# A change to a kernel

A Trainium2 kernel in raw Bass. Each change is traced through the code before it is run; then its result is given, and at the end why.

## The inputs

The reference program's inputs, by name, type and shape:

~~~text
x: float32 [12500, 256]
src: int32 [200000]
dst: int32 [200000]
L0_gnn_W: float32 [256, 512]
L0_gnn_b: float32 [256]
L0_ffn_router_w: float32 [8, 256]
L0_ffn_w1: float32 [8, 256, 256]
L0_ffn_b1: float32 [8, 256]
L0_ffn_w2: float32 [8, 256, 256]
L0_ffn_b2: float32 [8, 256]
~~~

## The kernel

This version passes the check below. Parts that the changes do not touch are left out, as marked.

~~~python
import concourse.bass as bass
from concourse import mybir
from concourse.alu_op_type import AluOpType as ALU
from contextlib import ExitStack
P = 128
N = 12500
D = 256
E = 8
EDGES = 200000
T = (N + P - 1) // P
TAIL = N - (T - 1) * P
NP = T * P
CH = 125
NCH = EDGES // CH
GC = 32
NG = NCH // GC
BITS = 7
EXP0 = 16
POW0 = 4 * 6 + 1
KEPT = 70
LATE = 4
ND = NG // 2
LAG = 2
IB = ND - LAG
PA = ND + 1
WD = 8
ONE8 = 0x38
KP, KR = 100, 4
H1, H2 = 7, 14
TP = H1 * H2
assert TP >= T
KEY = 16384
B = 7
NB = T // B
G = E * (E - 1) // 2
NT = (N + G * (P - 1)) // P
AHEAD = 4
NW = (NT + AHEAD - 1) // AHEAD
EBITS = 3
ROW = D + 4
PADID = NP - 1
DEPTH = 8
BLK = 9
PAIRS = T // 2
LBANK = [2, 3, 6, 7]
TBANK = [0, 1, 4, 5]
PBANK = [4, 5, 0, 1, 6, 7]
RG = 28
ROUTED = [(n, min(RG, T - n)) for n in range(0, T, RG)]
PIECES = [(n, B) for n in range(0, T - B, B)] + [(91, 4), (95, 3)]
TURNED = [(n, t, min(2, first + more - t)) for n, (first, more) in enumerate(PIECES) for t in range(first, first + more, 2)]
OB = 7
SCALE = 64.0
EPS = 1e-5
def gathered(n):
    return 16 * sum(PIECES[k][1] for k in range(n % 2, n + 1, 2))
def turned(t):
    return sum(at < t for _, at, _ in TURNED)
class Count:
    def __init__(self, eng, sem):
        self.eng, self.sem, self.base, self.n = eng, sem, 0, 0
    def start(self, base):
        self.base, self.n = base, 0
    def done(self, instruction):
        instruction.then_inc(self.sem, 1)
        self.n += 1
    def settle(self):
        self.eng.wait_ge(self.sem, self.base + self.n)
def gnn_moe(nc, x, src_cols, edge_rows, wg, bg, rw, w1, b1, w2, b2, out):
    f32, f16, bf16, i32, u16, u8, f8 = (mybir.dt.float32, mybir.dt.float16, mybir.dt.bfloat16, mybir.dt.int32, mybir.dt.uint16,
                               mybir.dt.uint8, mybir.dt.float8e4)
    ACT = mybir.ActivationFunctionType
    AX = mybir.AxisListType
    ds = bass.ds
    SIZE = {f32: 4, i32: 4, f16: 2, bf16: 2, u16: 2}
    agg_rows = nc.dram_tensor("agg_rows", [NP + P, D], f32).ap()
    tok_rows = nc.dram_tensor("tok_rows", [NP, ROW], f32).ap()
    key_rows = nc.dram_tensor("key_rows", [NCH, 2 * CH], i32).ap()
    ctx = ExitStack()
    with ctx:
        def sb(name, shape, dt):
            return ctx.enter_context(nc.sbuf_tensor(name, shape, dt))
        def sem(name):
            return ctx.enter_context(nc.semaphore(name))
# ... lines 85 to 129 left out
        arena = sb("arena", [P, arena_bytes], u8)
        class Arena:
            def __init__(self, base, size):
                self.at, self.base, self.size = 0, base, size
            def take(self, shape, dt):
                n = SIZE[dt]
                for s in shape[1:]:
                    n *= s
                a = self.base[0:shape[0], self.at:self.at + n].bitcast(dt)
                self.at += (n + 31) // 32 * 32
                assert self.at <= self.size, self.at
                names = "abcdef"[:len(shape) - 1]
                if len(names) > 1:
                    a = a.rearrange(f"p ({' '.join(names)}) -> p {' '.join(names)}",
                                    **{k: s for k, s in zip(names, shape[1:])})
                return a
        xs = Arena(big, T * D * 4).take([P, T, D], f32)
        one = Arena(arena, arena_bytes)
        block_of = one.take([CH, NCH], u16)
        word_of = one.take([CH, NCH], u16)
        byte_of = one.take([CH, NCH], u16)
        hi1 = one.take([CH, NCH], u16)
        hi2 = one.take([CH, NCH], u16)
        prep = Arena(arena, arena_bytes)
        prep.at = one.at
        src_rows = prep.take([P, NCH], i32)
        srcs = src_rows[0:CH, :].bitcast(u16).rearrange("p (n q) -> p n q", q=2)[:, :, 0]
        node = prep.take([CH, NCH], u16)
        part = prep.take([CH, NCH], u16)
        odd = prep.take([CH, NCH], u16)
        oh_lo = one.take([CH, 2 * GC, WD, WD], u16)
        oh_lo8 = oh_lo.rearrange("p c a w -> p (c a w)").bitcast(f8).rearrange("p (c n) -> p c n", n=P)
        oh_word = one.take([CH, 2 * GC, WD], bf16)
        oh_block = one.take([CH, 2 * GC, WD, 2], bf16)
        oh_hi = one.take([CH, GC, TP, 2], bf16)
        oh_1 = one.take([CH, GC, H1, 2], bf16)
        oh_2 = one.take([CH, GC, H2, 2], bf16)
        weigh = one.take([CH, GC, H1, 2], bf16)
        iota = one.take([P, P, 2], bf16)
        digit = one.take([CH, 2, 3, 2 * GC, 2], u16)
        iota8 = one.take([P, WD], bf16)
        xn = one.take([P, 2, 2, D], f32)
        rowh = one.take([P, 2, 2 * D], f16)
        rowl = one.take([P, 2, 2 * D], f16)
        xh = one.take([P, 2, 2 * D], f16)
        xl = one.take([P, 2, 2 * D], f16)
        pb = one.take([P, 2, 2 * D], f32)
        wst = one.take([P, 2, 2 * D], f32)
        wgf = wst.rearrange("p k d -> p (k d)")
        onesh = one.take([P, P], f16)
        brow = one.take([P, D], f16)
        bpart = xn[0:1, 0, :, :].rearrange("p a d -> p (a d)").bitcast(f16)[:, 0:3 * D].rearrange("p (n d) -> p n d", d=D)
        brest = pb[0:1, 0, 0:D]
        late = Arena(big, T * D * 4)
        late.at = KEPT * D * 4
# ... lines 185 to 210 left out
        part_i = three.take([G, 2, T], i32)
        base = three.take([64, T], bf16)
        gcol = three.take([G, 4], f32)
        gcol_i = three.take([G, 2], i32)
# ... lines 215 to 237 left out
        bank = [ctx.enter_context(nc.psum_tensor(f"bank{i}", [P, 512], f32)) for i in range(8)]
# ... lines 239 to 242 left out
        s_wst = [sem("s_wst0"), sem("s_wst1")]
        w_prep = sem("w_prep")
        zeroed, iota_ready, consts_ready = sem("zeroed"), sem("iota_ready"), sem("consts_ready")
        pool_done, vec_done, act_done = sem("pool_done"), sem("vec_done"), sem("act_done")
        self_taken = sem("self_taken")
        std_ready, ln_ready, var_ready = sem("std_ready"), sem("ln_ready"), sem("var_ready")
        onehots_ready, onehots_used = sem("onehots_ready"), sem("onehots_used")
        xn_ready, xt_ready, xh_ready, xl_ready = sem("xn_ready"), sem("xt_ready"), sem("xh_ready"), sem("xl_ready")
        rowh_ready, rowl_ready, w_high = sem("rowh_ready"), sem("rowl_ready"), sem("w_high")
        g_ready, self_added, agg_copied = sem("g_ready"), sem("self_added"), sem("agg_copied")
        brow_zeroed, bparts_ready, s_brows = sem("brow_zeroed"), sem("bparts_ready"), sem("s_brows")
        agg_stored = [sem("agg_stored0"), sem("agg_stored1")]
        s_brow = sem("s_brow")
        cid_ready, scaled = sem("cid_ready"), sem("scaled")
        tables_ready, linear_high = sem("tables_ready"), sem("linear_high")
        groups_begun, digits_ready, digits_used = sem("groups_begun"), sem("digits_ready"), sem("digits_used")
        er_full = [sem("er_full0"), sem("er_full1")]
        er_used, gat_ready = sem("er_used"), sem("gat_ready")
        consts3_ready = sem("consts3_ready")
        s_b2, b2_scaled = sem("s_b2"), sem("b2_scaled")
        pg_full = [sem("pg_full0"), sem("pg_full1")]
        pg_used = sem("pg_used")
        t_ready, tt_ready, ttc_ready, lg_ready = sem("t_ready"), sem("tt_ready"), sem("ttc_ready"), sem("lg_ready")
        ttl_ready, rw_ready = sem("ttl_ready"), sem("rw_ready")
        rows_stored = [sem("rows_stored0"), sem("rows_stored1")]
        m2_ready, lexp_ready = sem("m2_ready"), sem("lexp_ready")
        meta_ready, meta_stored = sem("meta_ready"), sem("meta_stored")
        hot_ready, counts_ready, nt_ready, start_ready = (sem("hot_ready"), sem("counts_ready"), sem("nt_ready"),
                                                          sem("start_ready"))
        ends_ready, spread_ready, place_ready, tabp_ready, tab_ready = (
            sem("ends_ready"), sem("spread_ready"), sem("place_ready"), sem("tabp_ready"), sem("tab_ready"))
# ... lines 274 to 286 left out
        def key_part(rows, q):
            return rows[q * KP * KR:(q + 1) * KP * KR, :].rearrange("(p r) c -> p (r c)", r=KR)
        def tokens(a, t, n):
            return a[ds(t * P, n * P), :].rearrange("(s p) d -> p s d", p=P)
        def tile(i, u, d):
            return i + (u + d) // DEPTH, (u + d) % DEPTH
        def wait_tile(eng, semaphore, i, u, more):
            count = i * DEPTH + (u + more)
            if not isinstance(count, int) or count > 0:
                eng.wait_ge(semaphore, count)
# ... lines 297 to 316 left out
        def word(eng, k):
            return eng.value_load(tab[0:1, ds(k, 1)])
        def load_experts(eng, known, i, u):
            k = u // AHEAD
            if u % AHEAD == 0 and u < NT:
                known[k] = word(eng, i * (DEPTH // AHEAD) + k)
        def experts_of(known, u):
            codes = known[u // AHEAD] >> (2 * EBITS * (u % AHEAD))
            return [codes & (E - 1), (codes >> EBITS) & (E - 1)]
        @block.sync
        def _(sp):
            def load_x(c):
                sp.dma_start(xs[:, c * x_chunk:(c + 1) * x_chunk, :], tokens(x, c * x_chunk, x_chunk)).then_inc(s_x[c], 16)
            def load_late(c):
                first = KEPT + c * LATE
                n = min(LATE, T - 1 - first)
                sp.dma_start(xs[:, first:first + n, :], tokens(x, first, n)).then_inc(s_late[c], 16)
                if first + n == T - 1:
                    sp.dma_start(xs[0:TAIL, T - 1, :], x[(T - 1) * P:N, :]).then_inc(s_late[c], 16)
            sp.dma_start(src_rows, src_cols).then_inc(s_src, 16)
            sp.wait_ge(s_src, 16)
            sp.dma_start(bgs[:, :], bg.rearrange("(a d) -> a d", a=1).broadcast_to([P, D])).then_inc(s_small, 16)
            load_x(0)
            sp.dma_start(wgf, wg).then_inc(s_wg, 16)
# ... lines 341 to 353 left out
            def load_weight(w, e, k):
                sp.dma_start(wst[:, k, :].rearrange("p (c f) -> p c f", c=2),
                             w[ds(e, 1), :, :].rearrange("e (c k) f -> k (e c) f", k=P)).then_inc(s_wst[k], 16)
            def store_agg(i, k):
                sp.wait_ge(agg_copied, i + 1)
                sp.dma_start(agg_rows[ds(2 * i * P, 2 * P), :].rearrange("(k p) d -> p k d", p=P),
                             pb[:, k, :].rearrange("p (k d) -> p k d", k=2)).then_inc(agg_stored[k], 16)
            def store_and_load(i, k, w, e):
                store_agg(i, k)
                sp.wait_ge(w_prep, i - IB)
                load_weight(w, e, k)
# ... lines 365 to 389 left out
            sp.dma_start(b2t.rearrange("p e d -> p (e d)"),
                         b2.rearrange("(a e) d -> a (e d)", a=1).broadcast_to([P, E * D])).then_inc(s_b2, 16)
            for n, (first, more) in enumerate(PIECES):
                sp.wait_ge(t_ready, first + more)
# ... lines 394 to 400 left out
        def _(pool):
            did = Count(pool, pool_done)
            gp = nc.gpsimd
            gp.iota(iota, [[1, P], [0, 2]], 0, 0, allow_small_or_imprecise_dtypes=True).then_inc(iota_ready, 1)
            gp.iota(iota8, [[1, WD]], 0, 0, allow_small_or_imprecise_dtypes=True).then_inc(iota_ready, 1)
            gp.memset(brow, 0.0).then_inc(brow_zeroed, 1)
            for j in range(GC):
# ... lines 408 to 412 left out
            did.done(gp.memset(minus1[:, :], -1.0))
            gp.iota(nid[:, :], [[P, T]], 0, 1, allow_small_or_imprecise_dtypes=True).then_inc(consts_ready, 1)
            did.done(gp.memset(ident[:, :], 0.0))
            did.done(gp.memset(identh[:, :], 0.0))
# ... lines 417 to 420 left out
            for m, v in ((ident, 1.0), (identh, 1.0), (nidenth, -1.0), (idents, SCALE)):
                gp.affine_select(out=m[:, :], in_=m[:, :], compare_op=ALU.not_equal, fill=v, base=0,
                                 pattern=[[-1, P]], channel_multiplier=1).then_inc(consts_ready, 1)
            gp.iota(kcode, [[KEY, CH]], KEY, 0).then_inc(consts3_ready, 1)
            def early_norm(p, k):
                of = ds(2 * p, 2)
                pool.wait_ge(std_ready, p + 1)
                first, rest = inv[:, 0, :], inv[:, 1, :]
                did.done(gp.tensor_tensor(first, stdb[:, k, :], minus1[:, :], ALU.pow))
                did.settle()
                did.done(gp.tensor_tensor(rest, stdb[:, k, :], first, ALU.mult))
                did.settle()
                did.done(gp.tensor_scalar(rest, rest, -1.0, 2.0, ALU.mult, ALU.add))
                did.settle()
                did.done(gp.tensor_tensor(rstd[:, of], first, rest, ALU.mult))
                did.settle()
                gp.tensor_tensor(nmr[:, of], negm[:, k, :], rstd[:, of], ALU.mult).then_inc(ln_ready, 1)
# ... lines 438 to 441 left out
            gp.memset(qr[0:32, :], float(P)).then_inc(consts3_ready, 1)
            gp.iota(iota2[:, :, :], [[1, P], [0, 2]], 0, 0, allow_small_or_imprecise_dtypes=True).then_inc(consts3_ready, 1)
            gp.iota(tval[:, :], [[1, T]], 0, 0, allow_small_or_imprecise_dtypes=True).then_inc(consts3_ready, 1)
            did.done(gp.memset(identg[:, :, :], 0.0))
            gp.iota(jrow[:, :], [[1, NT]], 0, 0, allow_small_or_imprecise_dtypes=True).then_inc(consts3_ready, 1)
            gp.iota(pone[:, :], [[1, 1]], 1, 1, allow_small_or_imprecise_dtypes=True).then_inc(consts3_ready, 1)
            did.done(gp.memset(steps[:, 0:1], 0.0))
            did.done(gp.memset(steps[:, 1:2], 1.0))
            gp.iota(rank, [[-1, E]], E, 0, allow_small_or_imprecise_dtypes=True).then_inc(consts3_ready, 1)
            did.settle()
            gp.affine_select(out=tri, in_=tri, compare_op=ALU.is_gt, fill=0.0, base=0,
                             pattern=[[1, P]], channel_multiplier=-1).then_inc(consts3_ready, 1)
            def low_rows(p, k):
                pool.wait_ge(rowh_ready, p + 1)
                gp.tensor_tensor(rowl[:, k, :], xn[:, k, :, :].rearrange("p a d -> p (a d)"), rowh[:, k, :],
                                 ALU.subtract).then_inc(rowl_ready, 1)
            early_norm(0, 0)
            pool.wait_ge(linear_high, 2)
            pool.wait_ge(s_small, 48)
            did.done(gp.tensor_scalar(brest, bgs[0:1, 0:D], SCALE, None, ALU.mult))
            did.settle()
# ... lines 463 to 466 left out
            gp.tensor_tensor(bpart[:, 2, :], brest, bpart[:, 1, :], ALU.subtract).then_inc(bparts_ready, 1)
            early_norm(1, 1)
            pool.wait_ge(s_wg, 16)
            did.done(gp.tensor_scalar(wgf, wgf, SCALE, None, ALU.mult))
            did.settle()
            gp.tensor_tensor(wgs[:, 1, :, :].rearrange("p a b -> p (a b)"), wgf,
                             wgs[:, 0, :, :].rearrange("p a b -> p (a b)"), ALU.subtract).then_inc(wgs_ready, 1)
            low_rows(0, 0)
            early_norm(2, 0)
            low_rows(1, 1)
            pool.wait_ge(s_edges, 64)
            for q in range(4):
                dst = keys[q].rearrange("p (r c) -> p r c", r=KR)[:, :, CH:2 * CH]
                last = gp.tensor_tensor(dst, dst, kcode[0:KP, :].unsqueeze(1).broadcast_to([KP, KR, CH]), ALU.add)
            last.then_inc(keys_ready, 1)
            early_norm(3, 1)
            low_rows(2, 0)
            for first in (0, 32):
                did.done(gp.affine_select(out=identg[:, :, :], in_=identg[:, :, :], compare_op=ALU.not_equal, fill=1.0,
                                          base=-first, pattern=[[-1, G], [0, 2]], channel_multiplier=1))
                did.settle()
            g = -1
            for a in range(E - 1):
                g += E - 1 - a
                change = float(a + 3 - E) if a < E - 2 else 0.0
                for r, v in ((0, 1.0 if a < E - 2 else 0.0), (1, change)):
                    did.done(gp.affine_select(out=steps[:, r:r + 1], in_=steps[:, r:r + 1], compare_op=ALU.not_equal,
                                              fill=v, base=-g, pattern=[[0, 1]], channel_multiplier=1))
                did.settle()
            pool.sem_inc(consts3_ready, 1)
            for p in range(4, PA):
                early_norm(p, p % 2)
                if p <= ND - 1:
                    low_rows(p - 1, (p - 1) % 2)
            pool.wait_ge(s_keys, 64)
            pool.wait_ge(cid_ready, 1)
            for b in range(NB):
                if b >= 2:
                    pool.wait_ge(er_used, b - 1)
                for s in range(B):
                    t = b * B + s
                    gp.indirect_dma_start(er[:, b % 2, s, :], None, key_rows,
                                          bass.IndirectOffsetOnAxis(cid[:, t:t + 1], 0)).then_inc(er_full[b % 2], 16)
            pool.wait_ge(agg_stored[0], 16 * (T // 4 + 1))
            pool.wait_ge(agg_stored[1], 16 * (T // 4))
            pool.wait_ge(s_brow, 16)
            for n, (first, more) in enumerate(PIECES):
                pool.wait_ge(gat_ready, (first + more - 1) // B + 1)
                if n >= 2:
                    pool.wait_ge(pg_used, n - 1)
                for s in range(more):
                    t = first + s
                    gp.indirect_dma_start(pg[:, n % 2, s, :], None, agg_rows,
                                          bass.IndirectOffsetOnAxis(gat[:, t:t + 1], 0)).then_inc(pg_full[n % 2], 16)
            def gather_tile(j):
                gp.indirect_dma_start(xg[:, j % DEPTH, :], None, tok_rows,
                                      bass.IndirectOffsetOnAxis(gidx[:, j:j + 1], 0)).then_inc(xg_full[j % DEPTH], 16)
            for k in range(2):
                pool.wait_ge(rows_stored[k], 16 * len(PIECES[k::2]))
            pool.wait_ge(gidx_ready, 1)
            pool.wait_ge(meta_stored, 16)
            for j in range(DEPTH):
                gather_tile(j)
            for j in range(NT):
                pool.wait_ge(o_ready, j + 1)
                gp.indirect_dma_start(out, bass.IndirectOffsetOnAxis(gidx[:, j:j + 1], 0), ob[:, j % DEPTH, :], None,
                                      bounds_check=N - 1, oob_is_err=False).then_inc(out_stored[j % DEPTH], 16)
# ... lines 534 to 536 left out
        def _(act):
            sc = nc.scalar
            def take_groups(d):
                act.wait_ge(onehots_used, 2 * d + 2)
                sums = bank[4][:, 0:2 * TP].bitcast(u16).rearrange("p (g t h) -> p g t h", g=2, h=2)
                for h in range(2):
                    g = 2 * d + h
                    last = sc.activation(vbuf[:, ds(g, 1), :].rearrange("p a t -> p (a t)"), sums[:, h, 0:T, 1], ACT.Copy,
                                         scale=pow2[:, ds(g, 1)].bitcast(f32))
                last.then_inc(scaled, 1)
# ... lines 547 to 549 left out
            def row(t):
                return xs[:, ds(t, 1), :].rearrange("p a d -> p (a d)")
            def sums(p, k):
                for h in range(2):
                    last = sc.activation(junk[h], row(2 * p + h), ACT.Identity, accum_out=sumb[:, k, h:h + 1])
                return last
            def means(k):
                adid.done(sc.activation(negm[:, k, :], sumb[:, k, :], ACT.Copy, scale=-1.0 / D))
            def squares(p, k):
                for h in range(2):
                    last = sc.activation(junk[2 + h], row(2 * p + h), ACT.Square, bias=negm[:, k, h:h + 1],
                                         accum_out=sqb[:, k, h:h + 1])
                return last
            def root(k):
                sc.activation(stdb[:, k, :], sqb[:, k, :], ACT.Sqrt, bias=eps[:, :], scale=1.0 / D).then_inc(std_ready, 1)
            def deviation(p, k):
                act.wait_ge(var_ready, p - PA + 1)
                sc.activation(stdb[:, k, :], mvb[:, k, :, 1], ACT.Sqrt, bias=eps[:, :]).then_inc(std_ready, 1)
            def take_self(i, k):
                sc.activation(xs[:, ds(2 * i, 2), :].rearrange("p a d -> p (a d)"), bank[2 + k][:, :], ACT.Copy,
                              scale=1.0 / SCALE).then_inc(self_taken, 1)
            def normalise(i, k):
                for h in range(2):
                    t = 2 * i + h
                    sc.activation(xn[:, k, h, :], xs[:, ds(t, 1), :].rearrange("p a d -> p (a d)"), ACT.Identity,
                                  bias=nmr[:, ds(t, 1)], scale=rstd[:, ds(t, 1)]).then_inc(xn_ready, 1)
            def take_high(i, k, first):
                act.wait_ge(xt_ready, i + 1)
                if not first:
                    act.wait_ge(g_ready, i - 1)
                sc.activation(xh[:, k, :], bank[k][:, :], ACT.Copy).then_inc(xh_ready, 1)
            def high_rows(i, k):
                act.wait_ge(xn_ready, 2 * i + 2)
                sc.activation(rowh[:, k, :], xn[:, k, :, :].rearrange("p a d -> p (a d)"), ACT.Copy).then_inc(rowh_ready, 1)
            def take_low(i, k, first):
                act.wait_ge(xt_ready, i + 1)
                if not first:
                    act.wait_ge(g_ready, i - 1)
                sc.activation(xl[:, k, :], bank[7][:, :], ACT.Copy).then_inc(xl_ready, 1)
            def take_products(i, k, first):
                act.wait_ge(g_ready, i + 1)
                if not first:
                    act.wait_ge(agg_stored[k], 8 * (i - k))
                sc.activation(pb[:, k, :], bank[5 + k][:, :], ACT.Copy, scale=1.0 / SCALE).then_inc(agg_copied, 1)
            def high_weight(m, k, ws, e):
                act.wait_ge(s_wst[k], 8 * (m - k) + 16)
                for c in range(2):
                    last = sc.activation(ws[0][c][:, ds(e, 1), :].rearrange("p e f -> p (e f)"),
                                         wst[:, k, c * D:(c + 1) * D], ACT.Copy, scale=SCALE)
                last.then_inc(w_high, 1)
            def take_digits(d, k):
                if not isinstance(d, int) or d >= 2:
                    act.wait_ge(digits_used, d - 1)
                for n, table in enumerate((word_of, byte_of, block_of)):
                    last = sc.activation(digit[:, k, n, :, :], table[:, ds(2 * GC * d, 2 * GC)].unsqueeze(2)
                                         .broadcast_to([CH, 2 * GC, 2]), ACT.Copy)
                last.then_inc(digits_ready, 1)
# ... lines 607 to 686 left out
            def copy_transposed(m):
                _, t, n = TURNED[m]
                act.wait_ge(tt_ready, t + n)
                if m >= 4:
                    act.wait_ge(lg_ready, m - 3)
                sc.activation(tTh[:, m % 4, 0:n * D], bank[TBANK[m % 4]][:, 0:n * D], ACT.Copy).then_inc(ttc_ready, 1)
            m = 0
            for n, (first, more) in enumerate(PIECES):
                if n == 2:
                    act.wait_ge(s_b2, 16)
                    flat = b2t.rearrange("p e d -> p (e d)")
                    sc.activation(flat, flat, ACT.Copy, scale=SCALE).then_inc(b2_scaled, 1)
                act.wait_ge(var_ready, T // 2 - PA + n + 1)
                sc.activation(std[:, first:first + more], mv[:, first:first + more, 1], ACT.Sqrt,
                              bias=eps[:, :]).then_inc(std_ready, 1)
# ... lines 702 to 726 left out
            def high_tokens(i, u):
                wait_tile(act, xd_ready, i, u, 1)
                wait_tile(act, h_ready, i, u, -3)
                sc.activation(xth[:, u % 4, :], bank[u % 2][:, 0:2 * P], ACT.Copy).then_inc(xth_ready, 1)
            def high_hidden(i, u):
                wait_tile(act, gelu_ready, i, u, 1)
                wait_tile(act, y_ready, i, u, -3)
                sc.activation(hh[:, u % 4, :], h32[:, u % 2, :], ACT.Copy).then_inc(hh_ready, 1)
            def gelu(i, u, e):
                wait_tile(act, h_ready, i, u, 1)
                wait_tile(act, hl_ready, i, u, -1)
                for x in range(2):
                    for f in range(2):
                        at = (2 * x + f) * P
                        last = sc.activation(h32[:, u % 2, at:at + P], bank[2 + u % 2][:, at:at + P], ACT.Gelu,
                                             bias=b1s[:, ds(e[x], 1), f], scale=1.0 / SCALE)
                last.then_inc(gelu_ready, 1)
            def first_bias(i, u, e):
                if not isinstance(i, int) or i > 0:
                    act.wait_ge(out_stored[u], 16 * i)
                sc.activation(ob[:, u, :], b2t[:, ds(e[0], 1), :].rearrange("p a d -> p (a d)"), ACT.Identity,
                              bias=xg[:, u, D + 1:D + 2], scale=xg[:, u, D + 2:D + 3]).then_inc(bias_ready, 1)
            def act_step(i, u, j, known):
                if j is None or 0 <= j - 1 < NT:
                    high_hidden(*tile(i, u, -1))
                if j is None or j + 2 < NT:
                    high_tokens(*tile(i, u, 2))
                if j is None or 0 <= j < NT:
                    e = experts_of(known, u if j is None else j)
                    first_bias(i, u, e)
                    gelu(i, u, e)
            schedule(act, act_step)
        @block.tensor
        def _(pe):
            mm = nc.tensor.matmul
            pe.wait_ge(consts_ready, 7)
            def groups_of_chunks(d):
                pe.wait_ge(onehots_ready, d + 1)
                if not isinstance(d, int) or d > 0:
                    pe.wait_ge(scaled, d)
                pe.sem_inc(groups_begun, 1)
                for h in range(2):
                    for c in range(GC):
                        at = h * GC + c
                        last = mm(bank[4][:, h * TP:(h + 1) * TP], oh_lo8[:, at, :], oh_hi[:, at // 2, :, c % 2],
                                  start=(c == 0), stop=(c == GC - 1))
                    last.then_inc(onehots_used, 1)
            def node_linear(i, k, first, early):
                pe.wait_ge(xl_ready, i + 1)
# ... lines 776 to 797 left out
            def node_halves(i, k, first):
                pe.wait_ge(rowl_ready, i + 1)
                if not first:
                    pe.wait_ge(xl_ready, i)
                for to, rows in ((bank[k], rowh), (bank[7], rowl)):
                    for n in range(4):
                        last = mm(to[:, n * P:(n + 1) * P], rows[:, k, n * P:(n + 1) * P], identh[:, :], start=True, stop=True)
                last.then_inc(xt_ready, 1)
            def node_transposes(i, k, first):
                pe.wait_ge(xn_ready, 2 * i + 2)
                if not first:
                    pe.wait_ge(xl_ready, i - 1)
                for h in range(2):
                    for c in range(2):
                        last = mm(bank[k][:, h * D + c * P:h * D + (c + 1) * P], xn[:, k, h, c * P:(c + 1) * P],
                                  ident[:, :], start=True, stop=True)
                last.then_inc(xt_ready, 1)
            def pe_pair(d, k, groups=True):
                known = isinstance(d, int)
                i = d - LAG
                if groups:
                    groups_of_chunks(d)
                if groups and (not known or i + 1 >= 0):
                    node_halves(i + 1, 1 - k, known and i + 1 < 1)
                elif not groups and i + 1 < T // 2:
                    node_transposes(i + 1, 1 - k, False)
                if not known or i >= 0:
                    node_linear(i, k, known and i < 2, groups)
# ... lines 826 to 839 left out
            def turn(m):
                n, first, more = TURNED[m]
                if m >= 4:
                    pe.wait_ge(ttl_ready, m - 3)
                for h in range(more):
                    t = first + h
                    pe.wait_ge(t_ready, t + 1)
                    for c in range(2):
                        last = nc.tensor.transpose(bank[TBANK[m % 4]][:, h * D + c * P:h * D + (c + 1) * P],
                                                   t32[:, n % 2, t - PIECES[n][0], c * P:(c + 1) * P], ident[:, :])
                    last.then_inc(tt_ready, 1)
# ... lines 851 to 879 left out
            def count(n):
                pe.wait_ge(hot_ready, n + 1)
                first, more = ROUTED[n]
                for t in range(first, first + more):
                    last = mm(bank[2][0:G, t:t + 1], hot[:, t // 2, :, t % 2], ones[:, 0:1], start=True, stop=True)
                return last
            def places_in(n, lhs, what, k):
                first, end = blocks[n]
                return mm(bank[PBANK[n]][:, 0:(end - first) * 2 * G], lhs,
                          what[:, first:end, :, :].rearrange("p t g q -> p (t g q)"), start=(k == 0), stop=(k == 1))
# ... lines 890 to 916 left out
            def tile_in(i, u):
                wait_tile(pe, xtl_ready, i, u, -1)
                pe.wait_ge(xg_full[u], 16 * i + 16)
                for c in range(2):
                    last = nc.tensor.transpose(bank[u % 2][:, c * P:(c + 1) * P], xg[:, u, c * P:(c + 1) * P], ident[:, :])
                last.then_inc(xd_ready, 1)
            def first_layer(e):
                parts = {}
                for x in range(2):
                    for w in range(2):
                        for c in range(2):
                            for f in range(2):
                                part = w1s[w][c][:, ds(e[x], 1), f * P:(f + 1) * P].rearrange("p a f -> p (a f)")
                                pe.lower_ap(part, for_matmul_weights=True)
                                parts[x, w, c, f] = part
                return parts
            def second_layer(e):
                parts = {}
                for x in range(2):
                    for w in range(2):
                        for c in range(2):
                            parts[x, w, c] = w2s[w][c][:, ds(e[x], 1), :].rearrange("p a d -> p (a d)")
                            pe.lower_ap(parts[x, w, c])
                return parts
# ... lines 941 to 953 left out
            def tile_out(i, u, parts):
                wait_tile(pe, hl_ready, i, u, 1)
                wait_tile(pe, o_ready, i, u, -1)
                for x in range(2):
                    to = bank[4 + u % 2][:, x * D:(x + 1) * D]
                    n = 0
                    for c in range(2):
                        for a, w in ((hh, 0), (hl, 0), (hh, 1)):
                            at = (2 * x + c) * P
                            last = mm(to, a[:, u % 4, at:at + P], parts[x, w, c], start=(n == 0), stop=(n == 5))
                            n += 1
                last.then_inc(y_ready, 1)
            def pe_step(i, u, j, known):
                if j is None or j + 2 < NT:
                    tile_in(*tile(i, u, 2))
                if j is None or 0 <= j < NT:
                    tile_hidden(i, u, first_layer(experts_of(known, u if j is None else j)))
                if j is None or 0 <= j - 2 < NT:
                    tile_out(*tile(i, u, -2), second_layer(experts_of(known, (u if j is None else j) - 2)))
            schedule(pe, pe_step)
        @block.vector
        def _(dve):
            ve = nc.vector
            did = Count(dve, vec_done)
            def step(instruction):
                did.done(instruction)
                did.settle()
            dve.wait_ge(s_src, 16)
            step(ve.tensor_copy(node, srcs))
            ve.tensor_scalar(word_of, node, 1, WD - 1, ALU.logical_shift_right, ALU.bitwise_and)
            did.done(ve.tensor_scalar(odd, node, 1, None, ALU.bitwise_and))
            did.done(ve.tensor_scalar(part, node, BITS, None, ALU.logical_shift_right))
            ve.tensor_scalar(block_of, node, 4, WD - 1, ALU.logical_shift_right, ALU.bitwise_and)
            dve.wait_ge(vec_done, did.n - 1)
            ve.tensor_scalar(byte_of, odd, float(255 * ONE8), float(ONE8), ALU.mult, ALU.add).then_inc(tables_ready, 1)
            did.settle()
            step(ve.tensor_scalar(hi1, part, 1.0 / H2, -0.48, ALU.mult, ALU.add))
            did.done(ve.scalar_tensor_tensor(hi2, hi1, -float(H2), part, ALU.mult, ALU.add))
            def statistics(p, k):
                for h in range(2):
                    last = ve.bn_stats(bst3[:, 2 * k + h, :], xs[:, ds(2 * p + h, 1), :].rearrange("p a d -> p (a d)"))
                did.done(last)
            def variance(k):
                for h in range(2):
                    last = ve.bn_aggr(mvb[:, k, h, :], bst3[:, 2 * k + h, :])
                last.then_inc(var_ready, 1)
            def layer_norm(p, k):
                of = ds(2 * p, 2)
                dve.wait_ge(std_ready, p + 1)
                step(ve.reciprocal(rstd[:, of], stdb[:, k, :]))
                ve.scalar_tensor_tensor(nmr[:, of], mvb[:, k, :, 0], -1.0, rstd[:, of], ALU.mult, ALU.mult
                                        ).then_inc(ln_ready, 1)
            def pairs(table, d):
                return table[:, ds(2 * d * GC, 2 * GC)].rearrange("p (c q) -> p c q", q=2).unsqueeze(2)
            def digit_of(k, n):
                return digit[:, k, n, :, :].unsqueeze(2).broadcast_to([CH, 2 * GC, WD // 2, 2])
            words_split = oh_word.rearrange("p c (w q) -> p c w q", q=2)
            def eq_words(d, k):
                dve.wait_ge(digits_ready, d + 1)
                did.done(ve.tensor_tensor(words_split, iota8[0:CH, :].rearrange("p (w q) -> p w q", q=2).unsqueeze(1)
                                          .broadcast_to([CH, 2 * GC, WD // 2, 2]), digit_of(k, 0), ALU.is_equal))
            def eq_blocks(k):
                ve.tensor_tensor(oh_block, iota[0:CH, 0:WD, :].unsqueeze(1).broadcast_to([CH, 2 * GC, WD, 2]),
                                 digit[:, k, 2, :, :].unsqueeze(2).broadcast_to([CH, 2 * GC, WD, 2]), ALU.is_equal)
            def word_bytes(k):
                ve.tensor_tensor(words_split, words_split, digit_of(k, 1), ALU.mult).then_inc(digits_used, 1)
            def low_onehots(h):
                of = slice(h * GC, (h + 1) * GC)
                shape = [CH, GC, WD, WD // 2, 2]
                return ve.tensor_tensor(oh_lo[:, of, :, :].rearrange("p c a (w q) -> p c a w q", q=2),
                                        words_split[:, of, :, :].unsqueeze(2).broadcast_to(shape),
                                        oh_block[:, of, :, :].unsqueeze(3).broadcast_to(shape), ALU.mult)
            def first_high(d):
                did.done(ve.tensor_tensor(oh_1, iota[0:CH, 0:H1, :].unsqueeze(1).broadcast_to([CH, GC, H1, 2]),
                                          pairs(hi1, d).broadcast_to([CH, GC, H1, 2]), ALU.is_equal))
            def second_high(d):
                ve.tensor_tensor(oh_2, iota[0:CH, 0:H2, :].unsqueeze(1).broadcast_to([CH, GC, H2, 2]),
                                 pairs(hi2, d).broadcast_to([CH, GC, H2, 2]), ALU.is_equal)
            def weigh_high():
                did.done(ve.tensor_tensor(oh_1, oh_1, weigh, ALU.mult))
            def high_products():
                shape = [CH, GC, H1, H2, 2]
                ve.tensor_tensor(oh_hi.rearrange("p c (a b) q -> p c a b q", a=H1), oh_2.unsqueeze(2).broadcast_to(shape),
                                 oh_1.unsqueeze(3).broadcast_to(shape), ALU.mult).then_inc(onehots_ready, 1)
            def add_self(i, k):
                dve.wait_ge(g_ready, i + 1)
                xp = xs[:, ds(2 * i, 2), :].rearrange("p a d -> p (a d)")
                ve.scalar_tensor_tensor(xp, bank[2 + k][:, :], 1.0 / SCALE, xp, ALU.mult, ALU.add
                                        ).then_inc(self_added, 1)
            def low_pair(i, k):
                dve.wait_ge(xh_ready, i + 1)
                dve.wait_ge(g_ready, i - 1)
                ve.tensor_tensor(xl[:, k, :], bank[k][:, :], xh[:, k, :], ALU.subtract).then_inc(xl_ready, 1)
            def low_weight(m, k, ws, e):
                dve.wait_ge(w_high, m + 1)
                for c in range(2):
                    high, low = (ws[n][c][:, ds(e, 1), :].rearrange("p e f -> p (e f)") for n in range(2))
                    last = ve.scalar_tensor_tensor(low, wst[:, k, c * D:(c + 1) * D], SCALE, high, ALU.mult, ALU.subtract)
                last.then_inc(w_prep, 1)
            latest = latest_found[:, :]
            def edge_step(d, k, base):
                known = isinstance(d, int)
                more = not known or d < ND - 1
                did.start(base)
                high_products()
                if more:
                    did.settle()
                    eq_words(d + 1, 1 - k)
                    eq_blocks(1 - k)
                    dve.wait_ge(onehots_ready, d + 1)
                    first_high(d + 1)
                    dve.wait_ge(vec_done, base + 1)
                    word_bytes(1 - k)
                    second_high(d + 1)
                    did.settle()
                    weigh_high()
                    dve.wait_ge(digits_used, d + 2)
                    dve.wait_ge(onehots_used, 2 * d + 1)
                    low_onehots(0)
                    dve.wait_ge(onehots_used, 2 * d + 2)
                    dve.wait_ge(vec_done, base + 3)
                    did.done(low_onehots(1))
                else:
                    dve.wait_ge(scaled, ND - 1)
                    left = NG - 2
                    while left % 2 == 0:
                        left //= 2
                        step(ve.tensor_tensor(vbuf[:, 0:left, :], vbuf[:, 0:left, :], vbuf[:, left:2 * left, :], ALU.max))
                    step(ve.tensor_tensor(latest, vbuf[:, 0, :], vbuf[:, 1, :], ALU.max))
                    for g in range(2, left):
                        step(ve.tensor_tensor(latest, latest, vbuf[:, g, :], ALU.max))
            dve.wait_ge(iota_ready, 3 + GC)
            first_high(0)
            did.settle()
            second_high(0)
            weigh_high()
            eq_words(0, 0)
            eq_blocks(0)
            did.settle()
            word_bytes(0)
            dve.wait_ge(digits_used, 1)
            low_onehots(0)
            did.done(low_onehots(1))
            per = 4
            for d in range(4):
                edge_step(d, d % 2, did.base + did.n)
            before = did.base + did.n - 4 * per
            with dve.Fori(2, ND // 2) as j:
                for k in range(2):
                    edge_step(2 * j + k, k, before + per * (2 * j + k))
            edge_step(ND - 1, (ND - 1) % 2, before + per * (ND - 1))
            for c in range(len(s_x)):
                dve.wait_ge(s_x[c], 16)
            def node_step(d):
                for c in range(len(s_late)):
                    if 2 * (d + 1) == KEPT + c * LATE:
                        dve.wait_ge(s_late[c], 16 if c < len(s_late) - 1 else 32)
                if d + 1 < T // 2:
                    statistics(d + 1, (d + 1) % 2)
                    did.settle()
                    variance((d + 1) % 2)
                if ND - 1 <= d - LAG < T // 2:
                    low_pair(d - LAG, d % 2)
                if d - LAG - 1 >= IB:
                    add_self(d - LAG - 1, (d - LAG - 1) % 2)
                m = d - ND - 1
                if 0 <= m < 2 * E:
                    low_weight(m, m % 2, (w1s, w2s)[m // E], m % E)
                if PA <= d < T // 2:
                    layer_norm(d, d % 2)
            dve.wait_ge(consts_ready, 7)
            dve.wait_ge(consts3_ready, 10)
            dve.wait_ge(scaled, ND)
            did.settle()
            for g in (NG - 2, NG - 1):
# ... lines 1129 to 1138 left out
            ve.memset(xs[:, T - 1, :], 0.0).then_inc(zeroed, 1)
            steps_left = list(range(ND, T // 2 + LAG + 1))
            for d in steps_left[:2]:
                node_step(d)
            for b in range(NB):
                of = slice(b * B, (b + 1) * B)
                dve.wait_ge(er_full[b % 2], 16 * B * (b // 2 + 1))
                for s in range(B):
                    t = b * B + s
                    last = ve.scalar_tensor_tensor(found[:, s, :], er[:, b % 2, s, 0:CH], nid[:, t:t + 1],
                                                   er[:, b % 2, s, CH:2 * CH], ALU.is_equal, ALU.mult)
                    if s == B // 2:
                        for d in steps_left[2 * b + 2:2 * b + 3]:
# ... lines 1152 to 1161 left out
            def route(c):
# ... lines 1163 to 1165 left out
                def wide(a):
                    return a[:, of].unsqueeze(2).broadcast_to([P, n, E])
# ... lines 1168 to 1190 left out
                ve.tensor_tensor(hot[:, pairs_of, :, :], iota2[:, 1:G + 1, :].unsqueeze(1).broadcast_to([P, n // 2, G, 2]),
                                 pidp[:, of].rearrange("p (t q) -> p t q", q=2).unsqueeze(2).broadcast_to([P, n // 2, G, 2]),
                                 ALU.is_equal).then_inc(hot_ready, 1)
            def low_turned(upto):
                while low_turned.done < upto:
                    m = low_turned.done
                    n = TURNED[m][2]
                    dve.wait_ge(ttc_ready, m + 1)
                    if m >= 4:
                        dve.wait_ge(lg_ready, m - 3)
                    ve.tensor_tensor(tTl[:, m % 4, 0:n * D], bank[TBANK[m % 4]][:, 0:n * D], tTh[:, m % 4, 0:n * D],
                                     ALU.subtract).then_inc(ttl_ready, 1)
                    low_turned.done += 1
# ... lines 1204 to 1293 left out
            def two(row, k):
                return row[:, 2 * OB * k:2 * OB * (k + 1)].rearrange("p (t q) -> p t q", q=2).unsqueeze(2)
# ... lines 1296 to 1319 left out
            def low_tokens(i, u):
                wait_tile(dve, xth_ready, i, u, 1)
                wait_tile(dve, h_ready, i, u, -3)
                ve.tensor_tensor(xtl[:, u % 4, :], bank[u % 2][:, 0:2 * P], xth[:, u % 4, :], ALU.subtract
                                 ).then_inc(xtl_ready, 1)
            def low_hidden(i, u):
                wait_tile(dve, hh_ready, i, u, 1)
                wait_tile(dve, y_ready, i, u, -3)
                ve.tensor_tensor(hl[:, u % 4, :], h32[:, u % 2, :], hh[:, u % 4, :], ALU.subtract).then_inc(hl_ready, 1)
            def second_bias(i, u, e):
                wait_tile(dve, bias_ready, i, u, 1)
                ve.scalar_tensor_tensor(ob[:, u, :], b2t[:, ds(e[1], 1), :].rearrange("p a d -> p (a d)"),
                                        xg[:, u, D + 3:D + 4], ob[:, u, :], ALU.mult, ALU.add).then_inc(biases_ready, 1)
            def residual(i, u):
                wait_tile(dve, biases_ready, i, u, 1)
                ve.scalar_tensor_tensor(ob[:, u, :], xg[:, u, 0:D], xg[:, u, D:D + 1], ob[:, u, :], ALU.mult, ALU.add
                                        ).then_inc(res_ready, 1)
            def first_expert(i, u):
                wait_tile(dve, y_ready, i, u, 1)
                wait_tile(dve, res_ready, i, u, 1)
                ve.scalar_tensor_tensor(ob[:, u, :], bank[4 + u % 2][:, 0:D], xg[:, u, D + 2:D + 3], ob[:, u, :],
                                        ALU.mult, ALU.add).then_inc(oa_ready, 1)
            def second_expert(i, u):
                wait_tile(dve, oa_ready, i, u, 1)
                ve.scalar_tensor_tensor(ob[:, u, :], bank[4 + u % 2][:, D:2 * D], xg[:, u, D + 3:D + 4], ob[:, u, :],
                                        ALU.mult, ALU.add).then_inc(o_ready, 1)
# ... lines 1346 to 1362 left out
def kernel(x, src, dst, L0_gnn_W, L0_gnn_b, L0_ffn_router_w, L0_ffn_w1, L0_ffn_b1, L0_ffn_w2, L0_ffn_b2):
# ... lines 1364 to 1383 left out
    args = [nc.dram_tensor(k, v.shape, mb.dt.from_np(v.dtype), kind="ExternalInput").ap() for k, v in arrays.items()]
    out = nc.dram_tensor("out", (N, D), mb.dt.float32, kind="ExternalOutput").ap()
# ... lines 1386 to 1388 left out
~~~

## The check

Each version is built for the chip and then run in the instruction-level simulator with its race detector on. The run must end, and the outputs must be finite and agree with the reference within bounds. A version can fail by a data race, a semaphore race, a deadlock, NaN or inf, wrong values, a read of memory that it has not written, or a refusal by the build. The simulator fills memory that was never written with NaN and refuses most reads of bytes that still belong to an earlier tile. The race detector takes semaphore waits and drains, with what follows from them, as order. Queue order serves between TensorE's matmuls and transposes, except in the row-tile case below; on another engine it does not order a compute instruction's write after an earlier compute instruction's read, whatever the distance. It also counts as data races, when nothing orders them, two engines on one PSUM bank and 32-partition quadrant, reads included; two matmuls from different row tiles of one tiling mode into one bank and quadrant; and two Pool instructions in which different Q7 cores both read or both write the same 16 partitions, the cores being counted from each operand's start partition. A wait on an engine's compute instruction covers its earlier compute instructions. Most reads of SBUF or PSUM bytes last written under another tensor's name are refused, padding included.

## Change 1, to the kernel above

~~~diff
--- before.py
+++ after.py
@@ -166,7 +166,7 @@
         oh_2 = one.take([CH, GC, H2, 2], bf16)
         weigh = one.take([CH, GC, H1, 2], bf16)
         iota = one.take([P, P, 2], bf16)
-        digit = one.take([CH, 2, 3, 2 * GC, 2], u16)
+        digit = one.take([CH, 2, 3, 2 * GC, 2], bf16)
         iota8 = one.take([P, WD], bf16)
         xn = one.take([P, 2, 2, D], f32)
         rowh = one.take([P, 2, 2 * D], f16)
@@ -255,6 +255,8 @@
         s_brow = sem("s_brow")
         cid_ready, scaled = sem("cid_ready"), sem("scaled")
         tables_ready, linear_high = sem("tables_ready"), sem("linear_high")
+        words_equal, words_weighed = sem("words_equal"), sem("words_weighed")
+        first_equal, first_weighed = sem("first_equal"), sem("first_weighed")
         groups_begun, digits_ready, digits_used = sem("groups_begun"), sem("digits_ready"), sem("digits_used")
         er_full = [sem("er_full0"), sem("er_full1")]
         er_used, gat_ready = sem("er_used"), sem("gat_ready")
@@ -494,10 +496,19 @@
                                               fill=v, base=-g, pattern=[[0, 1]], channel_multiplier=1))
                 did.settle()
             pool.sem_inc(consts3_ready, 1)
-            for p in range(4, PA):
-                early_norm(p, p % 2)
-                if p <= ND - 1:
-                    low_rows(p - 1, (p - 1) % 2)
+            early_norm(4, 0)
+            low_rows(3, 1)
+            for d in range(4, ND):
+                if d + 1 < ND:
+                    pool.wait_ge(words_equal, d + 2)
+                    gp.tensor_tensor(oh_word.rearrange("p c (w q) -> p c w q", q=2), oh_word.rearrange("p c (w q) -> p c w q", q=2),
+                                     digit[:, (d + 1) % 2, 1, :, :].unsqueeze(2).broadcast_to([CH, 2 * GC, WD // 2, 2]),
+                                     ALU.mult).then_inc(words_weighed, 1)
+                    pool.wait_ge(first_equal, d + 2)
+                    gp.tensor_tensor(oh_1, oh_1, weigh, ALU.mult).then_inc(first_weighed, 1)
+                early_norm(d + 1, (d + 1) % 2)
+                if d <= ND - 2:
+                    low_rows(d, d % 2)
             pool.wait_ge(s_keys, 64)
             pool.wait_ge(cid_ready, 1)
             for b in range(NB):
@@ -1010,13 +1021,14 @@
             words_split = oh_word.rearrange("p c (w q) -> p c w q", q=2)
             def eq_words(d, k):
                 dve.wait_ge(digits_ready, d + 1)
-                did.done(ve.tensor_tensor(words_split, iota8[0:CH, :].rearrange("p (w q) -> p w q", q=2).unsqueeze(1)
-                                          .broadcast_to([CH, 2 * GC, WD // 2, 2]), digit_of(k, 0), ALU.is_equal))
+                ve.tensor_tensor(words_split, iota8[0:CH, :].rearrange("p (w q) -> p w q", q=2).unsqueeze(1)
+                                 .broadcast_to([CH, 2 * GC, WD // 2, 2]), digit_of(k, 0), ALU.is_equal
+                                 ).then_inc(words_equal, 1)
             def eq_blocks(k):
                 ve.tensor_tensor(oh_block, iota[0:CH, 0:WD, :].unsqueeze(1).broadcast_to([CH, 2 * GC, WD, 2]),
                                  digit[:, k, 2, :, :].unsqueeze(2).broadcast_to([CH, 2 * GC, WD, 2]), ALU.is_equal)
             def word_bytes(k):
-                ve.tensor_tensor(words_split, words_split, digit_of(k, 1), ALU.mult).then_inc(digits_used, 1)
+                ve.tensor_tensor(words_split, words_split, digit_of(k, 1), ALU.mult).then_inc(words_weighed, 1)
             def low_onehots(h):
                 of = slice(h * GC, (h + 1) * GC)
                 shape = [CH, GC, WD, WD // 2, 2]
@@ -1024,13 +1036,13 @@
                                         words_split[:, of, :, :].unsqueeze(2).broadcast_to(shape),
                                         oh_block[:, of, :, :].unsqueeze(3).broadcast_to(shape), ALU.mult)
             def first_high(d):
-                did.done(ve.tensor_tensor(oh_1, iota[0:CH, 0:H1, :].unsqueeze(1).broadcast_to([CH, GC, H1, 2]),
-                                          pairs(hi1, d).broadcast_to([CH, GC, H1, 2]), ALU.is_equal))
+                ve.tensor_tensor(oh_1, iota[0:CH, 0:H1, :].unsqueeze(1).broadcast_to([CH, GC, H1, 2]),
+                                 pairs(hi1, d).broadcast_to([CH, GC, H1, 2]), ALU.is_equal).then_inc(first_equal, 1)
             def second_high(d):
                 ve.tensor_tensor(oh_2, iota[0:CH, 0:H2, :].unsqueeze(1).broadcast_to([CH, GC, H2, 2]),
                                  pairs(hi2, d).broadcast_to([CH, GC, H2, 2]), ALU.is_equal)
             def weigh_high():
-                did.done(ve.tensor_tensor(oh_1, oh_1, weigh, ALU.mult))
+                ve.tensor_tensor(oh_1, oh_1, weigh, ALU.mult).then_inc(first_weighed, 1)
             def high_products():
                 shape = [CH, GC, H1, H2, 2]
                 ve.tensor_tensor(oh_hi.rearrange("p c (a b) q -> p c a b q", a=H1), oh_2.unsqueeze(2).broadcast_to(shape),
@@ -1062,17 +1074,20 @@
                     eq_blocks(1 - k)
                     dve.wait_ge(onehots_ready, d + 1)
                     first_high(d + 1)
-                    dve.wait_ge(vec_done, base + 1)
-                    word_bytes(1 - k)
+                    if known and d < 4:
+                        dve.wait_ge(words_equal, d + 2)
+                        word_bytes(1 - k)
                     second_high(d + 1)
-                    did.settle()
-                    weigh_high()
-                    dve.wait_ge(digits_used, d + 2)
+                    if known and d < 4:
+                        dve.wait_ge(first_equal, d + 2)
+                        weigh_high()
+                    dve.wait_ge(first_equal, d + 2)
+                    dve.wait_ge(words_weighed, d + 2)
                     dve.wait_ge(onehots_used, 2 * d + 1)
-                    low_onehots(0)
+                    low_onehots(0).then_inc(digits_used, 1)
                     dve.wait_ge(onehots_used, 2 * d + 2)
-                    dve.wait_ge(vec_done, base + 3)
                     did.done(low_onehots(1))
+                    dve.wait_ge(first_weighed, d + 2)
                 else:
                     dve.wait_ge(scaled, ND - 1)
                     left = NG - 2
@@ -1083,18 +1098,20 @@
                     for g in range(2, left):
                         step(ve.tensor_tensor(latest, latest, vbuf[:, g, :], ALU.max))
             dve.wait_ge(iota_ready, 3 + GC)
+            did.settle()
             first_high(0)
-            did.settle()
             second_high(0)
+            dve.wait_ge(first_equal, 1)
             weigh_high()
             eq_words(0, 0)
             eq_blocks(0)
-            did.settle()
+            dve.wait_ge(words_equal, 1)
             word_bytes(0)
-            dve.wait_ge(digits_used, 1)
-            low_onehots(0)
+            dve.wait_ge(words_weighed, 1)
+            dve.wait_ge(first_weighed, 1)
+            low_onehots(0).then_inc(digits_used, 1)
             did.done(low_onehots(1))
-            per = 4
+            per = 1
             for d in range(4):
                 edge_step(d, d % 2, did.base + did.n)
             before = did.base + did.n - 4 * per
~~~

### Trace

1. The hunks, in order.
- `digit` changes from u16 to bf16. The size stays at 2 bytes per element.
- Four semaphores are added: `words_equal`, `words_weighed`, `first_equal`, `first_weighed`.
- Pool: the loop `for p in range(4, PA)` is replaced. The new loop also multiplies `oh_word` by `digit` and `oh_1` by `weigh`.
- VectorE helpers: `eq_words`, `word_bytes`, `first_high` and `weigh_high` now increment the new semaphores instead of `vec_done` or `digits_used`.
- `edge_step`: the two multiplies run on VectorE only for known `d < 4`. `digits_used` moves to `low_onehots(0)`. The waits on `base + 1`, `base + 3` and the middle `did.settle()` go.
- Start-up: the waits are rearranged and `per` goes from 4 to 1.

2. Values in `digit`. Words and blocks are 0 to 7. `byte_of` is 56 or 56 + 255*56 = 14336 = 7*2^11. All are exact in bf16. Products with a 0/1 `oh_word` are exact too, and `oh_lo` stays u16. ScalarE's Copy writes SBUF, so no PSUM write rule applies. Values close.

3. Pool trip counts. NCH = 1600, NG = 50, ND = 25, PA = 26. The old loop did `early_norm` 4..25 and `low_rows` 3..23. The new code does `early_norm(4)`, `low_rows(3)`, then `early_norm` 5..25 and `low_rows` 4..23. The sets are equal. Pool multiplies for d = 4..23, indices 5..24. VectorE multiplies index 0 at start-up and 1..4 in steps 0..3. Every index is covered once.

4. Semaphore values. Index n brings `words_equal` to n+1, so Pool's wait `d + 2` for index d+1 is right. `words_weighed` and `first_weighed` receive 1..5 from VectorE and 6..25 from Pool. Can a Pool increment meet a VectorE wait early? Pool's first needs `words_equal` 6, issued in step 4, after VectorE waited for 5 on both at step 3. The new waits in the loop are met in one order. `per = 1`: only `did.done(low_onehots(1))` counts per step. After step 3, `before` is N0 and step 4 starts at N0 + 4, which is the true count.

5. Legality of the Pool operands. All are SBUF, starting at partition 0 on 125 partitions. `words_split` is [125, 64, 4, 2] and the digit operand has a zero step on its third dimension, the forms VectorE used. Each core reads and writes its own partitions. `weigh` is not visibly filled in the printed lines, but VectorE read it before under `iota_ready, 3 + GC`. Pool reaches it behind `words_equal`, behind that same wait.

6. `digit` reuse. `take_digits(d)` waits `digits_used, d - 1`. That count is now reached by `low_onehots(0)` of index d-2, after VectorE waited `words_weighed, d - 1`. So `eq_words`, `eq_blocks` (through `first_equal` too) and Pool's read of that half precede the overwrite. Pool's read follows ScalarE's write through `digits_ready` and then `words_equal`. Closed.

7. Deadlock between Pool and VectorE. Step d needs Pool iteration d, which sits behind `early_norm(d)` and `low_rows(d - 1)`. `act_pair` is left out, so ScalarE's exact placement is unseen. However, `pe_pair(d)` calls `node_halves(d - 1)`, which waits `rowl_ready, d`, before TensorE reaches `groups_of_chunks(d + 1)`. Old Pool order already put `early_norm(d)` before `low_rows(d - 1)`, so their ScalarE inputs could not depend on groups d+1. Step d of VectorE needs only `onehots_used, 2 * d + 2`, which is groups d. The printed waits show no cycle. The later `digits_used` increment depends on at most the first half of groups d, which leaves the prefetch by two behind an earlier group; no cycle shows.

8. `oh_word` and `oh_block` in step d >= 4. `eq_words(d + 1)` overwrites after `did.settle()` on the previous `low_onehots(1)`, which orders the earlier reads. `low_onehots(0)` follows `words_weighed, d + 2`, which covers Pool's product. It also follows `first_equal, d + 2`; `first_high` comes after `eq_blocks`, so that wait covers `oh_block`. Closed.

9. `oh_1`. `first_high(d + 1)` writes after `onehots_ready, d + 1`, so after `high_products(d)` read it. Pool multiplies after `first_equal`. VectorE waits `first_weighed, d + 2` before the next `high_products`. Closed.

10. `oh_2`. Who orders `second_high(d + 1)` before `high_products(d + 1)` reads it? In the old code `weigh_high` came after `second_high`, incremented `vec_done` to `base + 3`, and `dve.wait_ge(vec_done, base + 3)` covered both. For d < 4 the new `weigh_high` still follows `second_high`, and the final `first_weighed` wait covers it. At start-up `words_equal, 1` covers `second_high(0)`.

11. The same at d = 4. The issue order is `first_high(5)`, `second_high(5)`, waits on `first_equal` 6, `words_weighed` 6, `onehots_used` 9, `low_onehots(0)`, wait `onehots_used` 10, `low_onehots(1)`, wait `first_weighed` 6. `first_equal` 6 is raised by `first_high(5)`, issued before `second_high(5)`. Pool's two increments depend only on `words_equal` 6 and `first_equal` 6. TensorE's counts belong to groups 4. None covers `second_high(5)`.

12. Step 5 opens with `high_products()`, reading `oh_2`; its `did.settle()` for N0 + 5, which would cover `second_high(5)`, stands after that read. The Trainium skill's VectorE page says the pipeline drain does not make a same-engine read-after-write safe without a semaphore. It also reports that one intervening VectorE operation removed the stale read in measurement, and two `low_onehots` stand between here. The check, however, takes waits and drains as order. Its explicit queue-order sentence speaks of write after read, which leaves some doubt for this read after write. The old code waited for `odd` before `byte_of` with two instructions between, so distance was not relied on there.

13. The reverse hazard on `oh_2`: `second_high(d + 2)` follows `onehots_ready, d + 2`, so the earlier read is done. That closes. The unordered write then read repeats from index 5 to 24.

14. Weighing. Values, counts, `digit` reuse and progress hold on the printed lines. The one open access is `oh_2`: from step 4 on, moving `weigh_high` to Pool removed the only VectorE completion that covered `second_high` before `high_products`. The forecast is a data race on `oh_2`, first at step 5. The remaining chance of a pass rests on the detector accepting queue order for a distant read after write.

Verdict before the run: it fails with a data race (chance of passing: 27 in 100).

### Result

The version failed with a data race.

~~~text
RaceCondition: Single-core race (core 0)
READ(arena) without proper synchronization with prior op WRITE(arena) which is DVE instruction #57, but this READ is only synchronized with DVE instructions through #56.
Prior Instruction I-22135 : DVE TensorTensor out=[dt.bfloat16@arena_set+20352:[[35328, 125], [1, 896]]] in=[dt.bfloat16@arena_set+21696:[[35328, 125], [0, 32], [1, 28]], dt.uint16@arena_set:R[DVE_tmp_22140][[35328, 125], [2, 32], [0, 14], [1, 2]]] op=AluOpType.is_equal 
Current Instruction I-22155 : DVE TensorTensor wait:S[first_weighed]>=R[DVE_tmp_22116] out=[dt.bfloat16@arena_set+13632:[[35328, 125], [1, 6272]]] in=[dt.bfloat16@arena_set+20352:[[35328, 125], [28, 32], [0, 7], [1, 28]], dt.bfloat16@arena_set+19904:[[35328, 125], [2, 224], [0, 14], [1, 2]]] op=AluOpType.mult  update:S[onehots_ready]++1
~~~

## Trying a fix

Steps 11 and 12 found it: DVE instruction #57, I-22135, is `second_high` writing `oh_2`; I-22155 is the next `high_products`. #56 fits `first_high`, whose `first_equal` is waited on. Issuing `second_high` before it puts the write under that wait without a new count.

~~~diff
--- before.py
+++ after.py
@@ -1074,9 +1074,9 @@
                     eq_blocks(1 - k)
                     dve.wait_ge(onehots_ready, d + 1)
+                    second_high(d + 1)
                     first_high(d + 1)
                     if known and d < 4:
                         dve.wait_ge(words_equal, d + 2)
                         word_bytes(1 - k)
-                    second_high(d + 1)
                     if known and d < 4:
                         dve.wait_ge(first_equal, d + 2)
~~~

`first_high` now raises `first_equal` after `second_high`, so the existing wait for `d + 2` covers the `oh_2` write before the next `high_products`. Both helpers still follow `onehots_ready, d + 1`, which protects the old contents. No count, buffer or cross-engine wait changes, and `per = 1` stays right. The main risk is a second fault that this race hid, likely in the left-out ScalarE order or in a later phase. Chance of passing: 84 in 100.

The patched version passed the check.

The pass confirms that `first_equal` now covers the `oh_2` write; the patched version was not run on a chip. The patch cures the fault with no new wait or count. It gives up some freedom of order: from step 4 on, Pool's multiply of `oh_1` can no longer start before `second_high` is done, which now completes before `first_equal` is raised. Start-up needs no mending, since `words_equal` 1 covers `second_high(0)`.

## Why change 1 failed

The decisive rule comes from the check and the message: a read after a write on VectorE needs a wait or a drain that covers the write, directly or by what follows from it, and queue order does not serve.

In the original kernel, `weigh_high` ran on VectorE after `second_high`, and `dve.wait_ge(vec_done, base + 3)` covered both. From step 4 on, the change runs that multiply on Pool, and Pool waits only for `first_equal`, which `first_high` raises before `second_high`. No wait ahead of the next `high_products` then covers the write of `oh_2`.

On a chip, not run: the Trainium skill's VectorE page measured stale same-engine reads, but found that one intervening VectorE operation removed them. Two `low_onehots` stand between here, so likely only the checker objects.

The trace in hindsight. The forecast was right, and steps 10 to 12 decided it. The result settles step 12's doubt about queue order for a distant read after write: two instructions between do not satisfy the detector.

One false detail is in step 6: "`eq_blocks` (through `first_equal` too)". For index 0, `first_high(0)` is issued before `eq_blocks(0)`, so `first_equal` 1 does not cover it; `words_weighed` 1, raised by `word_bytes(0)`, does. The closure still holds.

Step 7 rests partly on the left-out `act_pair`; the patched version's pass shows no deadlock there.

To carry over. When an instruction moves to another engine, list every earlier access on the old engine that the wait for its completion also covered. Check that each is still covered by a wait or a drain, directly or through another engine, before any conflicting access that queue order does not protect.
